# Edge sort: the Vector engine's rank scan, constants and per-part sums moved from SBUF to PSUM

A Trainium2 kernel in raw Bass, reviewed for correctness before it was run.

## The reference

~~~python
import numpy as np
import jax
import jax.numpy as jnp
def _softmax(x, axis=-1):
    return jax.nn.softmax(x, axis=axis)
def _gelu(x):
    return jax.nn.gelu(x, approximate=True)
def _silu(x):
    return jax.nn.silu(x)
def _sigmoid(x):
    return jax.nn.sigmoid(x)
def _layernorm(x, axis=-1, eps=1e-05):
    m = jnp.mean(x, axis=axis, keepdims=True)
    v = jnp.var(x, axis=axis, keepdims=True)
    return (x - m) / jnp.sqrt(v + eps)
def _scatter_add(tgt, idx, src, axis=0):
    return tgt.at[idx].add(src)
def _segment_sum(src, seg, n):
    return jax.ops.segment_sum(src, seg, n)
kernel_name = 'mk_gnn_resnorm_d4_gnn_r16_93faec'
def setup_inputs(seed: int=0):
    np.random.seed(seed)
    _w = jnp.asarray
    def _rec_inputs():
        import jax
        import jax.numpy as jnp
        _gk = jax.random.key(seed)
        x = -0.0003713 + 1 * jax.random.normal(jax.random.fold_in(_gk, 1), (6250, 128), jnp.float32)
        src = jax.random.randint(jax.random.fold_in(_gk, 2), (100000,), 0, 6250, jnp.int32)
        dst = jax.random.randint(jax.random.fold_in(_gk, 3), (100000,), 0, 6250, jnp.int32)
        _o = jnp.argsort(dst, stable=True)
        src = src[_o]
        dst = dst[_o]
        edge_attr_16 = 0.000254156 + 0.999948 * jax.random.normal(jax.random.fold_in(_gk, 12), (100000, 16), jnp.float32)
        edge_type_8 = jax.random.randint(jax.random.fold_in(_gk, 14), (100000,), 0, 8, jnp.int32)
        edge_weight1 = jax.random.uniform(jax.random.fold_in(_gk, 15), (100000, 1), jnp.float32, 0.0, 1)
        return (x, src, dst, edge_attr_16, edge_type_8, edge_weight1)
    x, src, dst, edge_attr_16, edge_type_8, edge_weight1 = _rec_inputs()
    def _L0_gnn_setup():
        import jax, jax.numpy as jnp
        import numpy as np
        N_NODES = 6250
        N_EDGES = 100000
        D_IN = 128
        D_OUT = 128
        EPS = 1e-12
        key = jax.random.key(seed)
        k1, k2, k3, k4, k5 = jax.random.split(key, 5)
        x = jax.random.normal(k1, (N_NODES, D_IN), dtype=jnp.float32)
        edge_index = jax.random.randint(k2, (2, N_EDGES), 0, N_NODES, dtype=jnp.int64)
        s = 1.0 / np.sqrt(D_IN)
        W_l = jax.random.uniform(k3, (D_IN, D_OUT), jnp.float32, -s, s)
        b_l = jax.random.uniform(k4, (D_OUT,), jnp.float32, -s, s)
        W_r = jax.random.uniform(k5, (D_IN, D_OUT), jnp.float32, -s, s)
        return {'x': x, 'edge_index': edge_index, 'W_l': W_l, 'b_l': b_l, 'W_r': W_r}
    _L0_gnn_all = _L0_gnn_setup()
    _L0_gnn_in = {k: v for k, v in _L0_gnn_all.items() if k in ('W_l', 'b_l', 'W_r')}
    del _L0_gnn_all
    def _L1_gnn_setup():
        import jax, jax.numpy as jnp
        import numpy as np
        N_NODES = 3125
        N_EDGES = 100000
        IN_FEAT = 128
        OUT_FEAT = 128
        NUM_RELS = 8
        key = jax.random.key(seed)
        k1, k2, k3, k4, k5, k6, k7 = jax.random.split(key, 7)
        x = jax.random.normal(k1, (N_NODES, IN_FEAT), dtype=jnp.float32)
        norm = jax.random.uniform(k2, (N_EDGES, 1), dtype=jnp.float32)
        src = jax.random.randint(k3, (N_EDGES,), 0, N_NODES)
        dst = jax.random.randint(k4, (N_EDGES,), 0, N_NODES)
        rel_type = jax.random.randint(k5, (N_EDGES,), 0, NUM_RELS)
        gain = float(np.sqrt(2.0))
        bound = gain * float(np.sqrt(6.0 / (IN_FEAT + OUT_FEAT)))
        weight = jax.random.uniform(k6, (NUM_RELS, IN_FEAT, OUT_FEAT), dtype=jnp.float32, minval=-bound, maxval=bound)
        bias = jax.random.uniform(k7, (OUT_FEAT,), dtype=jnp.float32, minval=-0.1, maxval=0.1)
        return {'x': x, 'norm': norm, 'weight': weight, 'bias': bias, 'src': src, 'dst': dst, 'rel_type': rel_type}
    _L1_gnn_all = _L1_gnn_setup()
    _L1_gnn_in = {k: v for k, v in _L1_gnn_all.items() if k in ('weight', 'bias')}
    del _L1_gnn_all
    def _L2_gnn_setup():
        import jax, jax.numpy as jnp
        import numpy as np
        N = 6250
        E = 100000
        ANN = 128
        HID = 128
        S = ANN + HID
        L = 5
        MLP_H = 256
        OUT = 128
        def _forward(x, edge_index, W, w_ih, w_hh, b_ih, b_hh, l0_w, l0_b, l1_w, l1_b):
            n = x.shape[0]
            s = W.shape[-1]
            src, dst = (edge_index[0], edge_index[1])
            h = jnp.pad(x, ((0, 0), (0, s - x.shape[-1])))
            def step(h, Wl):
                m = h @ Wl
                agg = jax.ops.segment_sum(m[src], dst, num_segments=n)
                gi = agg @ w_ih.T + b_ih
                gh = h @ w_hh.T + b_hh
                ir, iz, in_ = jnp.split(gi, 3, axis=-1)
                hr, hz, hn = jnp.split(gh, 3, axis=-1)
                r = jax.nn.sigmoid(ir + hr)
                z = jax.nn.sigmoid(iz + hz)
                ng = jnp.tanh(in_ + r * hn)
                h_new = (1.0 - z) * ng + z * h
                return (h_new, None)
            h, _ = jax.lax.scan(step, h, W)
            cat = jnp.concatenate([h, x], axis=-1)
            y = jax.nn.relu(cat @ l0_w.T + l0_b)
            y = jax.nn.relu(y @ l1_w.T + l1_b)
            return y
        key = jax.random.key(seed)
        ks = jax.random.split(key, 12)
        sc = 0.05
        return {'x': jax.random.normal(ks[0], (N, ANN), dtype=jnp.float32), 'edge_index': jax.random.randint(ks[1], (2, E), 0, N, dtype=jnp.int64), 'W': jax.random.normal(ks[2], (L, S, S), dtype=jnp.float32) * sc, 'w_ih': jax.random.normal(ks[3], (3 * S, S), dtype=jnp.float32) * sc, 'w_hh': jax.random.normal(ks[4], (3 * S, S), dtype=jnp.float32) * sc, 'b_ih': jax.random.normal(ks[5], (3 * S,), dtype=jnp.float32) * sc, 'b_hh': jax.random.normal(ks[6], (3 * S,), dtype=jnp.float32) * sc, 'l0_w': jax.random.normal(ks[7], (MLP_H, S + ANN), dtype=jnp.float32) * sc, 'l0_b': jax.random.normal(ks[8], (MLP_H,), dtype=jnp.float32) * sc, 'l1_w': jax.random.normal(ks[9], (OUT, MLP_H), dtype=jnp.float32) * sc, 'l1_b': jax.random.normal(ks[10], (OUT,), dtype=jnp.float32) * sc}
    _L2_gnn_all = _L2_gnn_setup()
    _L2_gnn_in = {k: v for k, v in _L2_gnn_all.items() if k in ('W', 'w_ih', 'w_hh', 'b_ih', 'b_hh', 'l0_w', 'l0_b', 'l1_w', 'l1_b')}
    del _L2_gnn_all
    def _L3_gnn_setup():
        import jax, jax.numpy as jnp
        import numpy as np
        N = 3125
        E = 50000
        D = 128
        DE = 16
        key = jax.random.key(seed)
        ks = jax.random.split(key, 12)
        def lin(k, fan_in, fan_out):
            bound = 1.0 / np.sqrt(fan_in)
            kw, kb = jax.random.split(k)
            W = jax.random.uniform(kw, (fan_in, fan_out), jnp.float32, -bound, bound)
            b = jax.random.uniform(kb, (fan_out,), jnp.float32, -bound, bound)
            return (W, b)
        x = jax.random.normal(ks[0], (N, D), jnp.float32)
        edge_index = jax.random.randint(ks[1], (2, E), 0, N, jnp.int64)
        edge_attr = jax.random.normal(ks[2], (E, DE), jnp.float32)
        eW1, eb1 = lin(ks[3], 2 * D + DE, D)
        eW2, eb2 = lin(ks[4], D, D)
        nW1, nb1 = lin(ks[5], 2 * D, D)
        nW2, nb2 = lin(ks[6], D, D)
        return {'x': x, 'edge_index': edge_index, 'edge_attr': edge_attr, 'eW1': eW1, 'eb1': eb1, 'eW2': eW2, 'eb2': eb2, 'nW1': nW1, 'nb1': nb1, 'nW2': nW2, 'nb2': nb2}
    _L3_gnn_all = _L3_gnn_setup()
    _L3_gnn_in = {k: v for k, v in _L3_gnn_all.items() if k in ('eW1', 'eb1', 'eW2', 'eb2', 'nW1', 'nb1', 'nW2', 'nb2')}
    del _L3_gnn_all
    return {'x': x, 'src': src, 'dst': dst, 'edge_attr_16': edge_attr_16, 'edge_type_8': edge_type_8, 'edge_weight1': edge_weight1, 'L0_gnn_W_l': _L0_gnn_in['W_l'], 'L0_gnn_b_l': _L0_gnn_in['b_l'], 'L0_gnn_W_r': _L0_gnn_in['W_r'], 'L1_gnn_weight': _L1_gnn_in['weight'], 'L1_gnn_bias': _L1_gnn_in['bias'], 'L2_gnn_W': _L2_gnn_in['W'], 'L2_gnn_w_ih': _L2_gnn_in['w_ih'], 'L2_gnn_w_hh': _L2_gnn_in['w_hh'], 'L2_gnn_b_ih': _L2_gnn_in['b_ih'], 'L2_gnn_b_hh': _L2_gnn_in['b_hh'], 'L2_gnn_l0_w': _L2_gnn_in['l0_w'], 'L2_gnn_l0_b': _L2_gnn_in['l0_b'], 'L2_gnn_l1_w': _L2_gnn_in['l1_w'], 'L2_gnn_l1_b': _L2_gnn_in['l1_b'], 'L3_gnn_eW1': _L3_gnn_in['eW1'], 'L3_gnn_eb1': _L3_gnn_in['eb1'], 'L3_gnn_eW2': _L3_gnn_in['eW2'], 'L3_gnn_eb2': _L3_gnn_in['eb2'], 'L3_gnn_nW1': _L3_gnn_in['nW1'], 'L3_gnn_nb1': _L3_gnn_in['nb1'], 'L3_gnn_nW2': _L3_gnn_in['nW2'], 'L3_gnn_nb2': _L3_gnn_in['nb2']}
def reference(x, src, dst, edge_attr_16, edge_type_8, edge_weight1, L0_gnn_W_l, L0_gnn_b_l, L0_gnn_W_r, L1_gnn_weight, L1_gnn_bias, L2_gnn_W, L2_gnn_w_ih, L2_gnn_w_hh, L2_gnn_b_ih, L2_gnn_b_hh, L2_gnn_l0_w, L2_gnn_l0_b, L2_gnn_l1_w, L2_gnn_l1_b, L3_gnn_eW1, L3_gnn_eb1, L3_gnn_eW2, L3_gnn_eb2, L3_gnn_nW1, L3_gnn_nb1, L3_gnn_nW2, L3_gnn_nb2):
    import jax
    import jax.numpy as jnp
    def _L0_gnn_ref(x, edge_index, W_l, b_l, W_r):
        import jax, jax.numpy as jnp
        import numpy as np
        N_NODES = 6250
        N_EDGES = 100000
        D_IN = 128
        D_OUT = 128
        EPS = 1e-12
        n = x.shape[0]
        src = edge_index[0]
        dst = edge_index[1]
        msg = x[src]
        summed = jax.ops.segment_sum(msg, dst, num_segments=n)
        cnt = jax.ops.segment_sum(jnp.ones((msg.shape[0],), x.dtype), dst, num_segments=n)
        mean = summed / jnp.maximum(cnt, 1.0)[:, None]
        out = mean @ W_l + b_l + x @ W_r
        norm = jnp.sqrt(jnp.sum(out * out, axis=-1, keepdims=True))
        return out / jnp.maximum(norm, EPS)
    def _L1_gnn_ref(x, norm, weight, bias, src, dst, rel_type):
        import jax, jax.numpy as jnp
        import numpy as np
        N_NODES = 3125
        N_EDGES = 100000
        IN_FEAT = 128
        OUT_FEAT = 128
        NUM_RELS = 8
        n_nodes = x.shape[0]
        hw = jnp.einsum('ni,rio->rno', x, weight)
        msg = hw[rel_type, src] * norm
        h = jax.ops.segment_sum(msg, dst, num_segments=n_nodes)
        h = jax.nn.relu(h + bias)
        return h
    def _L2_gnn_ref(x, edge_index, W, w_ih, w_hh, b_ih, b_hh, l0_w, l0_b, l1_w, l1_b):
        import jax, jax.numpy as jnp
        import numpy as np
        N = 6250
        E = 100000
        ANN = 128
        HID = 128
        S = ANN + HID
        L = 5
        MLP_H = 256
        OUT = 128
        def _forward(x, edge_index, W, w_ih, w_hh, b_ih, b_hh, l0_w, l0_b, l1_w, l1_b):
            n = x.shape[0]
            s = W.shape[-1]
            src, dst = (edge_index[0], edge_index[1])
            h = jnp.pad(x, ((0, 0), (0, s - x.shape[-1])))
            def step(h, Wl):
                m = h @ Wl
                agg = jax.ops.segment_sum(m[src], dst, num_segments=n)
                gi = agg @ w_ih.T + b_ih
                gh = h @ w_hh.T + b_hh
                ir, iz, in_ = jnp.split(gi, 3, axis=-1)
                hr, hz, hn = jnp.split(gh, 3, axis=-1)
                r = jax.nn.sigmoid(ir + hr)
                z = jax.nn.sigmoid(iz + hz)
                ng = jnp.tanh(in_ + r * hn)
                h_new = (1.0 - z) * ng + z * h
                return (h_new, None)
            h, _ = jax.lax.scan(step, h, W)
            cat = jnp.concatenate([h, x], axis=-1)
            y = jax.nn.relu(cat @ l0_w.T + l0_b)
            y = jax.nn.relu(y @ l1_w.T + l1_b)
            return y
        return _forward(x, edge_index, W, w_ih, w_hh, b_ih, b_hh, l0_w, l0_b, l1_w, l1_b)
    def _L3_gnn_ref(x, edge_index, edge_attr, eW1, eb1, eW2, eb2, nW1, nb1, nW2, nb2):
        import jax, jax.numpy as jnp
        import numpy as np
        N = 3125
        E = 50000
        D = 128
        DE = 16
        row, col = (edge_index[0], edge_index[1])
        edge_input = jnp.concatenate([x[row], x[col], edge_attr], axis=-1)
        h = jax.nn.silu(edge_input @ eW1 + eb1)
        m_ij = jax.nn.silu(h @ eW2 + eb2)
        agg = jax.ops.segment_sum(m_ij, row, num_segments=x.shape[0])
        node_input = jnp.concatenate([x, agg], axis=-1)
        update = jax.nn.silu(node_input @ nW1 + nb1) @ nW2 + nb2
        return x + update
    edge_index = jnp.stack([src, dst])
    x = _layernorm(x + _L0_gnn_ref(x, edge_index, L0_gnn_W_l, L0_gnn_b_l, L0_gnn_W_r), axis=-1)
    x = _layernorm(x + _L1_gnn_ref(x, edge_weight1, L1_gnn_weight, L1_gnn_bias, src, dst, edge_type_8), axis=-1)
    x = _layernorm(x + _L2_gnn_ref(x, edge_index, L2_gnn_W, L2_gnn_w_ih, L2_gnn_w_hh, L2_gnn_b_ih, L2_gnn_b_hh, L2_gnn_l0_w, L2_gnn_l0_b, L2_gnn_l1_w, L2_gnn_l1_b), axis=-1)
    x = _layernorm(x + _L3_gnn_ref(x, edge_index, edge_attr_16, L3_gnn_eW1, L3_gnn_eb1, L3_gnn_eW2, L3_gnn_eb2, L3_gnn_nW1, L3_gnn_nb1, L3_gnn_nW2, L3_gnn_nb2), axis=-1)
    return x
_drawn_inputs = setup_inputs
def setup_inputs(seed=0):
    import zlib
    import numpy as np
    out = dict(_drawn_inputs(seed))
    spreads = {}
    factors = {'edge_attr_16': 8.0, 'L2_gnn_l0_b': 3.191, 'L3_gnn_eb1': 8.0, 'L3_gnn_nb1': 8.0}
    for name, (base, spread) in spreads.items():
        noise = np.random.default_rng([zlib.crc32(name.encode()), seed]).standard_normal(out[name].shape)
        drawn = base * np.exp(spread * noise) if base else spread * noise
        out[name] = jnp.asarray(drawn.astype(out[name].dtype))
    for name, factor in factors.items():
        out[name] = (out[name] * factor).astype(out[name].dtype)
    return out
~~~

## The kernel before

This version passed the check below.

Parts that the change does not touch are left out, as marked.

~~~python
from contextlib import ExitStack
import concourse.bass as bass
from concourse import mybir
F32 = mybir.dt.float32
I32 = mybir.dt.int32
ALU = mybir.AluOpType
ACT = mybir.ActivationFunctionType
AX = mybir.AxisListType
D = 128
LANES = 125
TILES = 50
NODES = LANES * TILES
PAIRS = TILES // 2
PAIR = 2 * LANES
EDGES = 100000
RELS = 8
ATTR = 16
SLOT = 128
WIDE = TILES * SLOT
COLS = 784
PART = 112
PART_ENDS = [32, *range(PART, 784 + 1, PART)]
PARTS = len(PART_ENDS)
SPARES = SLOT * COLS - EDGES
FULL_LANES, LAST_EDGES = EDGES // COLS, EDGES % COLS
SPLIT = 112
HALF = 4
GROUP = 16
RING = 32
CHUNKS = -(-((EDGES + TILES * (SLOT - 1)) // SLOT) // RING) * RING
TURNS = CHUNKS // RING
AHEAD = 3
PITCH = CHUNKS + HALF
assert (PITCH - CHUNKS) * SLOT >= SPARES
ONEHOTS = 4
CREDIT = 8
LAG = 3
DEEP = 16
FETCH = 8
LOADED = 8
TILE_COLS = 8
REC1 = 4
REC2 = 2 + ATTR
REC_LATE = REC2 + 1
LATE = 448
LATE_LAYER, LATE_ROUND, LATE_LAST = 66, 66, 52
assert 2 * LATE_LAYER + 4 * LATE_ROUND + LATE_LAST == LATE
STATE = 2 * D
GATES = 3 * STATE
LN_EPS = 1e-5
NORM_EPS = 1e-12
# ... lines 52 to 76 left out
        if i is not None or off >= 0:
            eng.wait_ge(sem, self.number(i, off) * per + per)
def semaphores(nc, c):
    made = []
    def clear():
        nc.clear_and_free_semaphores(made)
        nc.all_engine_barrier()
    def sem(name):
        made.append(nc.alloc_semaphore(name))
        return made[-1]
    c.callback(clear)
    return sem
def tables(nc, c):
    def dram(name, shape, dt=F32):
        return nc.dram_tensor(f"{name}_table", shape, dt, kind="Internal").ap()
    return dict(
        slots1=dram("slots1", (SLOT * PITCH, REC1)),
        slots2=dram("slots2", (SLOT * PITCH, REC2)),
        chunk_tile1=dram("chunk_tile1", (SLOT * TILE_COLS,), I32),
        chunk_tile2=dram("chunk_tile2", (SLOT * TILE_COLS,), I32),
        x2=dram("x2", (NODES, D)),
        rel=dram("rel", (NODES * RELS, D)),
        state=[dram("state0", (NODES, STATE)), dram("state1", (NODES, STATE))],
        late=dram("late", (SLOT, LATE * REC_LATE)),
        xcol=dram("xcol", (NODES, D)),
    )
def sort_edges(nc, K, T, scattered, src, dst, edge_attr, edge_type, edge_weight):
    with ExitStack() as c:
        def sb(name, shape, dt=F32):
            return c.enter_context(nc.sbuf_tensor(name, shape, dt))
        sem = semaphores(nc, c)
        L, C = SLOT, COLS
        FIVE = 5
        SIGNED = 25
        OVER = -(-(1 << 16) // TILES)
        SC_RING, SC_HALF = 16, 8
        SC_TURNS = C // SC_RING
        TURN_ENDS = [end // SC_RING for end in PART_ENDS]
        NOW_TURNS = (C - LATE) // SC_RING
        LAST_TURNS = 3
        key_i = [sb("dst_i", [L, C], I32), sb("src_i", [L, C], I32)]
        type_i = sb("type_i", [L, C], I32)
        iota_i, chunk_i = sb("iota_i", [128, 128], I32), sb("chunk_i", [128, TILE_COLS], I32)
        tile_no_i, tile_no = sb("tile_no_i", [128, TILES + 1], I32), sb("tile_no", [128, TILES + 1])
        spare_i, spare, off_tile = sb("spare_i", [L, C], I32), sb("spare", [L, C]), sb("off_tile", [L, C])
        bucket = sb("bucket", [L, C])
        lane = [sb("dst_lane", [L, C]), sb("src_lane", [L, C])]
        row = [sb("dst_row", [L, C]), sb("src_row", [L, C])]
        tmp = sb("tmp", [L, C])
        tmp_i = sb("tmp_i", [L, C], I32)
        is_tile, rank = sb("is_tile", [L, FIVE, PART]), sb("rank", [L, FIVE, PART])
        found, slot_i = sb("found", [L, PART]), sb("slot_i", [L, PART], I32)
        slot_f, unused = sb("slot_f", [L, PART]), sb("unused", [L, FIVE, C])
        ones_c = sb("ones_c", [L, PART])
        norm = sb("norm", [L, C])
        rel_row = sb("rel_row", [L, C])
        attr = sb("attr", [L, C, ATTR])
        hist = sb("hist", [L, 128])
        total_i = sb("total_i", [128, TILES + 1], I32)
        chunks, size = sb("chunks", [128, TILES + 1]), sb("size", [128, TILES + 1])
        smaller, order = sb("smaller", [TILES, TILES]), sb("order", [128, TILES])
        below = sb("below", [L, TILES + 1 - SIGNED])
        edge_of = sb("edge_of", [128, TILES + 1])
        type_f = sb("type_f", [L, C])
        first, end, last = sb("first", [128, TILES]), sb("end", [128, TILES]), sb("last", [128, TILES])
        base = sb("base", [L, TILES])
        less = sb("less", [128, TILES, TILES])
        begun, ended = sb("begun", [128, TILE_COLS, TILES]), sb("ended", [128, TILE_COLS, TILES])
        tile_f, slot_t = sb("tile_f", [128, TILE_COLS]), sb("slot_t", [128, TILES])
        tile_i = [sb("tiles1_i", [128, TILE_COLS], I32), sb("tiles2_i", [128, TILE_COLS], I32)]
        fill2 = sb("fill2", [128, CHUNKS // 8, REC2])
        late_all = sb("late_all", [L, LATE, REC_LATE])
        signs = late_all[:].rearrange("p c w -> p (c w)")[:, 0:FIVE * C].rearrange("p (n c) -> p n c", n=FIVE)
        row_stage = sb("row_stage", [L, SC_RING], I32)
        rec1_stage, rec2_stage = sb("rec1_stage", [L, SC_RING, REC1]), sb("rec2_stage", [L, SC_RING, REC2])
        count_ps = c.enter_context(nc.psum_tensor("count_ps", [128, 2, 256], F32))
        first_ps = c.enter_context(nc.psum_tensor("first_ps", [128, 512], F32))[:, 0:TILES]
        made, cast = sem("const_made"), sem("const_cast")
        key_in, rest_in, attr_in = [sem("dst_in"), sem("src_in")], sem("rest_in"), sem("attr_in")
        rel_made, hist_set, bucketed, below_ok = sem("rel_made"), sem("hist_set"), sem("bucketed"), sem("below_ok")
        smaller_ok, first_ok = sem("smaller_ok"), sem("first_ok")
        spares_made = sem("spares_made")
        filled, filled1, filled2 = sem("filled"), sem("filled1"), sem("filled2")
        step_s = sem("dve_step")
        hist_done, counted = sem("hist_done"), sem("counted")
        tile_done, tile_out = sem("tile_done"), sem("tile_out")
        rows_done = sem("rows_done")
        staged, stage_step = sem("staged"), sem("stage_step")
        late_made, late_out, rec_in = sem("late_made"), sem("late_out"), sem("rec_in")
        block = c.enter_context(nc.Block())
        def lanes_of(a):
            whole = a[0:FULL_LANES * C].rearrange("(p c) -> p c", c=C)
            return whole, a[FULL_LANES * C:EDGES].rearrange("(p c) -> p c", p=1)
        @block.sync
        def _(sp):
            def load(t, a, done):
                whole, rest = lanes_of(a)
                sp.dma_start(t[FULL_LANES:L, LAST_EDGES:C],
                             a[0:C - LAST_EDGES].rearrange("(p c) -> p c", p=1)).then_inc(done, 16)
                sp.dma_start(t[0:SPLIT, :], whole[0:SPLIT]).then_inc(done, 16)
                sp.dma_start(t[SPLIT:FULL_LANES, :], whole[SPLIT:FULL_LANES]).then_inc(done, 16)
                sp.dma_start(t[FULL_LANES:L, 0:LAST_EDGES], rest).then_inc(done, 16)
            load(key_i[0], dst, key_in[0])
            load(key_i[1], src, key_in[1])
            load(type_i, edge_type, rest_in)
            load(norm, edge_weight.rearrange("e o -> (e o)"), rest_in)
            whole = edge_attr[0:FULL_LANES * C, :].rearrange("(p c) k -> p (c k)", c=C)
            flat = attr[:].rearrange("p c k -> p (c k)")
            sp.dma_start(flat[0:SPLIT, :], whole[0:SPLIT]).then_inc(attr_in, 16)
            sp.dma_start(flat[SPLIT:FULL_LANES, :], whole[SPLIT:FULL_LANES]).then_inc(attr_in, 16)
            sp.dma_start(flat[FULL_LANES:L, 0:LAST_EDGES * ATTR],
                         edge_attr[FULL_LANES * C:EDGES, :].rearrange("(p c) k -> p (c k)", p=1)).then_inc(attr_in, 16)
            sp.dma_start(flat[FULL_LANES:L, LAST_EDGES * ATTR:C * ATTR],
                         edge_attr[0:C - LAST_EDGES, :].rearrange("(p c) k -> p (c k)", p=1)).then_inc(attr_in, 16)
            sp.wait_ge(filled, 2)
            sp.dma_start(T["slots1"].rearrange("(p q) w -> p (q w)", p=128)[:, 0:CHUNKS * REC1],
                         K["rec"][:, 0:CHUNKS, :].rearrange("p q w -> p (q w)")).then_inc(filled1, 16)
            sp.wait_ge(filled, 4)
            slots2 = T["slots2"].rearrange("(p q) w -> p (q w)", p=128)
            wide = CHUNKS // 8 * REC2
            for e in range(8):
                sp.dma_start(slots2[:, e * wide:(e + 1) * wide], fill2[:].rearrange("p q w -> p (q w)"))\
                    .then_inc(filled2, 16)
            for k in range(2):
                sp.wait_ge(tile_done, k + 1)
                sp.dma_start(T[f"chunk_tile{k + 1}"].rearrange("(p j) -> p j", p=128), tile_i[k][:])\
                    .then_inc(tile_out, 16)
# ... lines 204 to 265 left out
        def _(act):
            def stage(i, h, turn, second):
# ... lines 268 to 271 left out
                if second:
                    act.copy(rec2_stage[:, s, 0].bitcast(I32), key_i[0][:, cols]).then_inc(stage_step, 1)
                    act.copy(rec2_stage[:, s, 1], lane[1][:, cols]).then_inc(stage_step, 1)
                    act.copy(rec2_stage[:, s, 2:REC2], attr[:, cols, :]).then_inc(stage_step, 1)
                else:
                    act.copy(rec1_stage[:, s, 0].bitcast(I32), key_i[1][:, cols]).then_inc(stage_step, 1)
                    act.copy(rec1_stage[:, s, 1], lane[0][:, cols]).then_inc(stage_step, 1)
                    act.copy(rec1_stage[:, s, 2].bitcast(I32), rel_row[:, cols]).then_inc(stage_step, 1)
                    act.copy(rec1_stage[:, s, 3], norm[:, cols]).then_inc(stage_step, 1)
                act.copy(row_stage[:, s], row[1 if second else 0][:, cols]).then_inc(staged, 1)
            def put_late():
                act.wait_ge(rows_done, 2 * PARTS)
                late = slice(C - LATE, C)
                act.copy(late_all[:, :, 0].bitcast(I32), key_i[0][:, late]).then_inc(late_made, 1)
                act.copy(late_all[:, :, 1], lane[1][:, late]).then_inc(late_made, 1)
                act.copy(late_all[:, :, 2:REC2], attr[:, late, :]).then_inc(late_made, 1)
                act.copy(late_all[:, :, REC2].bitcast(I32), row[1][:, late]).then_inc(late_made, 1)
            def signs_of(k):
                act.wait_ge(bucketed, k + 1)
                for t in range(SIGNED, TILES + 1):
                    n = t - SIGNED
                    if n >= FIVE:
                        act.wait_ge(below_ok, n - FIVE + 1)
                    act.activation(signs[:, n % FIVE, :], bucket[:], ACT.Sign, bias=edge_of[:, t:t + 1],
                                   accum_out=below[:, n:n + 1]).then_inc(below_ok, 1)
            signs_of(0)
            act.wait_ge(key_in[1], 64)
            act.wait_ge(rest_in, 128)
            act.wait_ge(rel_made, 3)
            act.wait_ge(rows_done, 1)
            for h in range(2):
                stage(0, h, None, False)
            for q in range(PARTS):
                act.wait_ge(rows_done, q + 1)
                for i in range(TURN_ENDS[q - 1] if q else 1, TURN_ENDS[q]):
                    for h in range(2):
                        stage(i, h, i, False)
            act.wait_ge(attr_in, 64)
            for q in range(PARTS):
                low, high = TURN_ENDS[q - 1] if q else 0, min(NOW_TURNS, TURN_ENDS[q])
                if low >= high:
                    continue
                act.wait_ge(rows_done, PARTS + q + 1)
                ends = [NOW_TURNS - LAST_TURNS, NOW_TURNS] if high == NOW_TURNS else [high]
                for end in ends:
                    for i in range(low, end):
                        for h in range(2):
                            stage(i, h, i + SC_TURNS, True)
                    if end == NOW_TURNS - LAST_TURNS:
                        put_late()
                    low = end
        @block.tensor
        def _(pe):
            pe.wait_ge(made, 10)
            pe.wait_ge(hist_set, 1)
            for k in range(2):
                pe.wait_ge(hist_done, k + 1)
                pe.matmul(count_ps[:, 1, 0:TILES], K["ones"][:], hist[:, 0:TILES], start=True, stop=True)
                pe.matmul(count_ps[:, 1, TILES:TILES + 1], hist[:], K["ones"][:, 0:1], start=True, stop=True)
                pe.matmul(count_ps[:, 0, 0:TILES], K["before"][:], hist[:, 0:TILES], start=True, stop=True)\
                    .then_inc(counted, 1)
                pe.wait_ge(smaller_ok, k + 1)
                pe.matmul(first_ps, K["ones"][0:TILES, :], smaller[:], start=True, stop=True).then_inc(first_ok, 1)
        @block.vector
        def _(dve):
            step = Steps(dve, step_s)
            square, wide = [128, TILES, TILES], [128, TILE_COLS, TILES]
            numbers = K["iota_row"][:, 0:TILES]
            step(dve.memset(ones_c[:], 1.0))
            dve.wait_ge(spares_made, 1)
            step(dve.tensor_copy(tmp[:], spare_i[:]))
            step(dve.scalar_tensor_tensor(spare[:], tmp[:], float(CHUNKS * SLOT), tmp[:], ALU.is_ge, ALU.mult))
            step(dve.tensor_scalar(off_tile[:], spare[:], 0.0, float(SLOT), ALU.is_gt, ALU.mult))
            step(dve.tensor_scalar(tmp[:], spare[:], 0.0, -1.0, ALU.is_equal, ALU.mult))
            step(dve.tensor_tensor(spare[:], spare[:], tmp[:], ALU.add))
            dve.wait_ge(made, 4)
            step(dve.tensor_copy(K["iota_row"][:], iota_i[:]))
            step(dve.tensor_copy(tile_no[:], tile_no_i[:]))
            step(dve.tensor_scalar(edge_of[:], K["iota_row"][:, 0:TILES + 1], -1.0, 0.5, ALU.mult, ALU.add))
            for k in range(2):
                dve.wait_ge(key_in[k], 64)
                step(dve.tensor_scalar(tmp_i[:], key_i[k][:], float(OVER), None, ALU.mult))
                step(dve.tensor_scalar(tmp_i[:], tmp_i[:], 16, None, ALU.arith_shift_right))
                step(dve.scalar_tensor_tensor(bucket[:], tmp_i[:], -float(TILES), key_i[k][:], ALU.mult, ALU.add))
                step(dve.tensor_single_scalar(tmp[:], bucket[:], 0.0, ALU.is_lt))
                step(dve.scalar_tensor_tensor(bucket[:], tmp[:], float(TILES), bucket[:], ALU.mult, ALU.add))
                step(dve.tensor_tensor(bucket[:], bucket[:], off_tile[:], ALU.max))
                if k == 0:
                    dve.sem_inc(bucketed, 1)
                for t in range((SIGNED if k == 0 else TILES) // FIVE):
                    for n in range(FIVE):
                        col = slice(t * FIVE + n, t * FIVE + n + 1)
                        ins = dve.tensor_scalar(unused[:, n, :], bucket[:], K["iota_row"][0:L, col], 0.0,
                                                ALU.is_equal, ALU.add, accum_out=hist[:, col])
                    step(ins)
                if k == 0:
                    dve.wait_ge(below_ok, TILES + 1 - SIGNED)
                    step(dve.tensor_tensor(hist[:, SIGNED:TILES], below[:, 0:TILES - SIGNED],
                                           below[:, 1:TILES - SIGNED + 1], ALU.subtract))
                    step(dve.tensor_single_scalar(hist[:, SIGNED:TILES], hist[:, SIGNED:TILES], 0.5, ALU.mult))
                dve.sem_inc(hist_done, 1)
                step(dve.tensor_tensor(lane[k][:], tmp_i[:], tmp[:], ALU.subtract))
                dve.wait_ge(counted, k + 1)
                step(dve.tensor_scalar(total_i[:], count_ps[:, 1, 0:TILES + 1], float(SLOT - 1), None, ALU.add))
                step(dve.tensor_scalar(total_i[:], total_i[:], 7, None, ALU.arith_shift_right))
                step(dve.tensor_copy(chunks[:], total_i[:]))
                step(dve.scalar_tensor_tensor(size[:], chunks[:], float(SLOT), tile_no[:], ALU.mult, ALU.add))
                step(dve.tensor_scalar(smaller[:], size[0:TILES, 0:TILES], size[0:TILES, TILES:TILES + 1],
                                       chunks[0:TILES, TILES:TILES + 1], ALU.is_gt, ALU.mult))
                dve.sem_inc(smaller_ok, 1)
                step(dve.tensor_copy(base[:], count_ps[:, 0, 0:TILES]))
                dve.wait_ge(first_ok, k + 1)
                step(dve.scalar_tensor_tensor(base[:], first_ps, float(SLOT), base[:], ALU.mult, ALU.add))
                def tables_of_tiles():
                    if k == 0:
                        step(dve.tensor_copy(K["chunk_no"][:], chunk_i[:]))
                    step(dve.tensor_copy(first[:], first_ps))
                    step(dve.tensor_tensor(less[:], size[:, None, 0:TILES].to_broadcast(square),
                                           size[:, 0:TILES, None].to_broadcast(square), ALU.is_lt))
                    step(dve.tensor_reduce(order[:], less[:], AX.X, ALU.add))
                    step(dve.tensor_tensor(end[:], first[:], chunks[:, 0:TILES], ALU.add))
                    step(dve.tensor_scalar(last[:], order[:], float(TILES - 1), float(1 << 20),
                                           ALU.is_equal, ALU.mult))
                    step(dve.tensor_tensor(end[:], end[:], last[:], ALU.add))
                    number = K["chunk_no"][:, :, None].to_broadcast(wide)
                    step(dve.tensor_tensor(begun[:], first[:, None, :].to_broadcast(wide), number, ALU.is_le))
                    step(dve.tensor_tensor(ended[:], end[:, None, :].to_broadcast(wide), number, ALU.is_le))
                    step(dve.tensor_tensor(begun[:], begun[:], ended[:], ALU.subtract))
                    step(dve.tensor_tensor(begun[:], begun[:], numbers[:, None, :].to_broadcast(wide), ALU.mult))
                    step(dve.tensor_reduce(tile_f[:], begun[:], AX.X, ALU.add))
                    step(dve.tensor_single_scalar(tile_i[k][:], tile_f[:], float(SLOT), ALU.mult))
                    dve.sem_inc(tile_done, 1)
                    step(dve.tensor_tensor(less[:], order[:, None, :].to_broadcast(square),
                                           numbers[:, :, None].to_broadcast(square), ALU.is_equal))
                    step(dve.tensor_tensor(less[:], less[:], numbers[:, None, :].to_broadcast(square), ALU.mult))
                    step(dve.tensor_reduce(slot_t[:], less[:], AX.X, ALU.add))
                    step(dve.tensor_copy(K[f"slot_tile{k + 1}"][:], slot_t[0:1, :]))
                    step(dve.tensor_single_scalar(K[f"slot_col{k + 1}"][:], slot_t[0:1, :], float(SLOT), ALU.mult))
                for q in range(PARTS):
                    low, high = PART_ENDS[q - 1] if q else 0, PART_ENDS[q]
                    cols, wide_q = slice(low, high), high - low
                    part = [L, FIVE, wide_q]
                    mine, at_rank = is_tile[:, :, 0:wide_q], rank[:, :, 0:wide_q]
                    step(dve.tensor_copy(row[k][:, cols], spare[:, cols]))
                    for t in range(TILES // FIVE):
                        tiles = slice(t * FIVE, t * FIVE + FIVE)
                        step(dve.tensor_tensor(mine, bucket[:, None, cols].to_broadcast(part),
                                               K["iota_row"][0:L, tiles][:, :, None].to_broadcast(part),
                                               ALU.is_equal))
                        for n in range(FIVE):
                            ins = dve.tensor_tensor_scan(at_rank[:, n, :], ones_c[:, 0:wide_q], mine[:, n, :],
                                                         base[:, t * FIVE + n:t * FIVE + n + 1], ALU.mult, ALU.add)
                        step(ins)
                        dve.tensor_copy(base[:, tiles], at_rank[:, :, wide_q - 1])
                        step(dve.tensor_tensor(mine, mine, at_rank, ALU.mult))
                        step(dve.tensor_reduce(found[:, 0:wide_q], mine.rearrange("p n c -> p c n"), AX.X, ALU.add))
                        step(dve.tensor_tensor(row[k][:, cols], row[k][:, cols], found[:, 0:wide_q], ALU.add))
                    step(dve.tensor_copy(tmp_i[:, cols], row[k][:, cols]))
                    step(dve.tensor_scalar(slot_i[:, 0:wide_q], tmp_i[:, cols], 7, None, ALU.arith_shift_right))
                    step(dve.tensor_scalar(tmp_i[:, cols], tmp_i[:, cols], SLOT - 1, None, ALU.bitwise_and))
                    step(dve.tensor_copy(slot_f[:, 0:wide_q], slot_i[:, 0:wide_q]))
                    step(dve.tensor_copy(tmp[:, cols], tmp_i[:, cols]))
                    step(dve.scalar_tensor_tensor(row[k][:, cols], tmp[:, cols], float(PITCH), slot_f[:, 0:wide_q],
                                                  ALU.mult, ALU.add))
                    dve.sem_inc(rows_done, 1)
                    if q == 1:
                        tables_of_tiles()
def held(eng, value, low, high):
    return bass.RuntimeValue.of_register_unchecked(eng.to_reg(value)).with_bounds(min_val=low, max_val=high)
class Turn:
    def __init__(self, eng, rnd, i, rounds=1):
        self.eng, self.i = eng, i
        self.first = i if isinstance(i, int) else None
        total = rounds * (TURNS + 2)
        turn, two, pair = rnd * TURNS + i, rnd * TILES + 2 * i, rnd * PAIRS + i
        if not isinstance(turn, int):
            turn, two, pair = (held(eng, v, 0, k * total) for v, k in ((turn, 1), (two, 2), (pair, 1)))
        self.turn, self.two, self.pair = turn, two, pair
    def chunks(self, more=0):
        return self.first is None or self.first * RING + more < CHUNKS
    def has(self, b, back=0):
        return self.first is None or 0 <= 2 * self.first + b - LAG - back < TILES
    def place(self, b, back=0):
        return self.two + (b - LAG - back)
    def place_in_round(self, b, back=0):
        return 2 * self.i + (b - LAG - back)
    def half(self, h):
        return self.turn * (2 * GROUP // HALF) + h
    def chunk(self, r):
        return self.turn * RING + r
    def column(self, r, n):
        return bass.ds(self.i * RING + r, n)
def turns(eng, rnd, body, rounds=1):
    for i in range(3):
        body(Turn(eng, rnd, i, rounds))
    with eng.Fori(3, TURNS - 1) as i:
        body(Turn(eng, rnd, i, rounds))
    body(Turn(eng, rnd, TURNS - 1, rounds))
    body(Turn(eng, rnd, TURNS, rounds))
def numbers_of(nc, eng, kind, table, at, n, high):
    _, values = nc.values_load_multi_w_load_instructions(
        table[0:1, bass.ds(at, n)], engines=[kind], min_val=0, max_val=high,
        skip_runtime_bounds_check_because="the sort on the chip makes only numbers of the 50 tiles")
    return values
PE, DVE, ACTE, SPE = (mybir.EngineType.PE, mybir.EngineType.DVE, mybir.EngineType.Activation, mybir.EngineType.SP)
# ... lines 477 to 494 left out
def gather_rows(pool, K, S, table, width, word, rnd):
    for c in range(CHUNKS):
# ... lines 497 to 499 left out
        pool.indirect_dma_start(
            out=K["rows"][:, r, 0:width], out_offset=None, in_=table,
            in_offset=bass.IndirectOffsetOnAxis(ap=K["rec"][:, c, word:word + 1].bitcast(I32), axis=0))\
            .then_inc(S.row_in[r // HALF], 16)
class Late:
# ... lines 505 to 513 left out
    def scatter(self, pool, n, nth):
        pool.wait_ge(self.loaded, 16 * nth)
        for c in range(n):
            pool.indirect_dma_start(
                out=self.T["slots2"],
                out_offset=bass.IndirectOffsetOnAxis(ap=self.K["late_rec"][:, c, REC2:REC_LATE].bitcast(I32), axis=0),
                in_=self.K["late_rec"][:, c, 0:REC2], in_offset=None).then_inc(self.done, 16)
def sum_half(pe, K, S, prod, turn, h, width, by_row, scaled=None):
# ... lines 522 to 538 left out
def build_onehots(dve, K, S, q, cols):
    dve.tensor_tensor(K["onehot"][:, q], K["iota_row"][:, None, 0:LANES].to_broadcast([128, HALF, LANES]),
                      K["rec"][:, cols, 1:2].to_broadcast([128, HALF, LANES]), ALU.is_equal).then_inc(S.onehot, 1)
def build_first(dve, K, S):
    for q in range(AHEAD):
# ... lines 544 to 552 left out
def phase(nc, name):
    c = ExitStack()
    def sb(n, shape, dt=F32):
        return c.enter_context(nc.sbuf_tensor(f"{name}_{n}", shape, dt))
# ... lines 557 to 559 left out
    def bank(n):
        return c.enter_context(nc.psum_tensor(f"{name}_{n}", [128, 512], F32))
# ... lines 562 to 585 left out
def layer0(nc, K, T, late, x, w_l, b_l, w_r, rel_weight):
    c, sb, sem, bank = phase(nc, "l0")
    with c:
# ... lines 589 to 600 left out
        S = GatherSems(sem, "g")
# ... lines 602 to 607 left out
        x1t_ps_ok, x1t_ok, rel_ps_ok, rel_ok, stored = (
            sem(n) for n in ("x1t_ps_ok", "x1t_ok", "rel_ps_ok", "rel_ok", "stored"))
        block = c.enter_context(nc.Block())
        agg, state = K["agg"], K["state"]
        ahalves = halves_of(agg)
        FIRST = D // 2 + 1
# ... lines 614 to 800 left out
def layer1(nc, K, T, late, bias, w_ih, w_hh, b_ih, b_hh, l0_w, l1_w):
    c, sb, sem, bank = phase(nc, "l1")
    with c:
# ... lines 804 to 809 left out
        S = GatherSems(sem, "g")
# ... lines 811 to 813 left out
        x2_ok, tr_ok, kept, stored = sem("x2_ok"), sem("tr_ok"), sem("kept"), [sem("stored0"), sem("stored1")]
        block = c.enter_context(nc.Block())
        agg, state = K["agg"], K["state"]
        def sums(col):
            return agg[0:LANES, bass.ds(col, D)]
        @block.sync
        def _(sp):
            sp.dma_start(bias_all[:], bias.rearrange("(a f) -> a f", a=1).to_broadcast([LANES, D]))\
                .then_inc(loaded, 16)
            state_rows = T["state"][0].rearrange("(p t) w -> p t w", p=LANES)
# ... lines 824 to 827 left out
            for q in range(5):
                tiles = slice(q * TILES // 5, (q + 1) * TILES // 5)
                sp.dma_start(state_rows[:, tiles, D:STATE], zero_rows[:]).then_inc(zeroed, 16)
            def body(turn):
                for b in range(2):
# ... lines 833 to 915 left out
def layer2(nc, K, T, late, w, l0_b, l1_b, e_w1, e_b1, rounds):
    c, sb, sem, bank = phase(nc, "l2")
    with c:
# ... lines 919 to 929 left out
        S = GatherSems(sem, "g")
# ... lines 931 to 941 left out
        x3_kept, col_out = sem("x3_kept"), [sem("col_out0"), sem("col_out1")]
        block = c.enter_context(nc.Block())
        state, agg = halves_of(K["state"]), halves_of(K["agg"])
        w_comb, w_hh = K["w_comb"], K["w_hh_t"]
# ... lines 946 to 950 left out
        LAST = rounds - 1
        STORED = 16 * PAIRS
# ... lines 953 to 955 left out
        def _(sp):
            with nc.allow_non_contiguous_dma(reason="a few biases by partition"):
                sp.dma_start(b0[:], l0_b.rearrange("(q p) -> p q", p=128)).then_inc(loaded, 16)
            sp.dma_start(b1[:], l1_b.rearrange("(a f) -> a f", a=1).to_broadcast([LANES, D])).then_inc(loaded, 16)
            for k in range(2):
                sp.dma_start(w_edge[:, k, :], e_w1[k * D:(k + 1) * D, :]).then_inc(loaded, 16)
# ... lines 962 to 1250 left out
def edge_mlp(nc, K, T, late, row_in, e_w1, e_w2, e_b2, n_w1, n_b1, n_w2, n_b2, out):
    c, sb, sem, bank = phase(nc, "l3")
    with c:
        HALVES = CHUNKS // HALF
        W = HALF * D
        LEAD = 2
        NODE_LAG = 4
        K["chunk_col2"] = sb("chunk_col2", [1, CHUNKS], I32)
        w_attr = sb("w_attr", [HALF * REC2, W])
        w2, b2 = sb("w2", [D, D]), sb("b2", [128, D])
# ... lines 1261 to 1281 left out
        x4_ok, stored = sem("x4_ok"), [sem("stored0"), sem("stored1")]
        block = c.enter_context(nc.Block())
        source_rows = K["agg"][0:LANES, 0:WIDE]
        x3_rows, x3t = K["agg"][0:LANES, WIDE:2 * WIDE], K["state"][:, WIDE:2 * WIDE]
# ... lines 1286 to 1299 left out
        def _(sp):
            table = T["slots2"].rearrange("(p q) w -> p q w", p=128)
            out_rows = out.rearrange("(p t) f -> p t f", p=LANES)
            STORE_LAG = NODE_LAG + 3
# ... lines 1304 to 1324 left out
            sp.dma_start(w2[:], e_w2).then_inc(loaded, 16)
            sp.dma_start(b2[:], e_b2.rearrange("(a f) -> a f", a=1).to_broadcast([128, D])).then_inc(loaded, 16)
            for k in range(2):
                sp.dma_start(w1n[:, k, :], n_w1[k * D:(k + 1) * D, :]).then_inc(loaded, 16)
            sp.dma_start(w2n[:], n_w2).then_inc(loaded, 16)
            sp.dma_start(b1n[:], n_b1.rearrange("(p a) -> p a", a=1)).then_inc(loaded, 16)
            sp.dma_start(b2n[:], n_b2.rearrange("(a f) -> a f", a=1).to_broadcast([LANES, D])).then_inc(loaded, 16)
            for block in range(DEEP // LOADED, HALVES // LOADED):
                load(block)
# ... lines 1334 to 1341 left out
        def _(pool):
            for half in range(HALVES):
# ... lines 1344 to 1348 left out
                for k in range(HALF):
                    pool.indirect_dma_start(
                        out=gathered[:, q, k * D:(k + 1) * D], out_offset=None, in_=T["xcol"],
                        in_offset=bass.IndirectOffsetOnAxis(ap=slots[:, half % DEEP, k, 0:1].bitcast(I32), axis=0))\
                        .then_inc(row_in[q], 16)
        @block.tensor
# ... lines 1355 to 1452 left out
        def _(dve):
            def step(i, off):
                if exists(i, off + 2):
                    q = (off + 2) % DEEP
                    wait_slots(dve, i, off + 2)
                    wait_half(dve, sum_ok, i, off + 2 - FETCH)
                    dve.tensor_tensor(onehot[:, q % FETCH], K["iota_row"][:, None, 0:LANES].to_broadcast([128, HALF, LANES]),
                                      slots[:, q, :, 1:2].to_broadcast([128, HALF, LANES]), ALU.is_equal)\
                        .then_inc(onehot_ok, 1)
                if exists(i, off):
# ... lines 1463 to 1467 left out
                if exists(i, off - 2):
                    wait_half(dve, msg_ps_ok, i, off - 2)
                    wait_half(dve, msg_ok, i, off - 3)
                    dve.tensor_tensor(pre2[:].rearrange("p (k f) -> p k f", k=HALF),
                                      msg_ps[:].rearrange("p (k f) -> p k f", k=HALF),
                                      b2[:, None, :].to_broadcast([128, HALF, D]), ALU.add).then_inc(pre2_ok, 1)
                if exists(i, off - 3):
                    cols = numbers_of(nc, dve, DVE, K["chunk_col2"], number(i, off - 3) * HALF, HALF,
# ... lines 1476 to 1505 left out
def gnn(nc, x, src, dst, edge_attr_16, edge_type_8, edge_weight1, L0_gnn_W_l, L0_gnn_b_l, L0_gnn_W_r,
# ... lines 1507 to 1509 left out
    with ExitStack() as c:
        K = {}
        def buffers(*specs):
            for name, shape, *dt in specs:
                K[name] = c.enter_context(nc.sbuf_tensor(name, shape, *(dt or [F32])))
        T = tables(nc, c)
        buffers(("ident", [128, 128]), ("iota_row", [128, 128]), ("ones", [128, 128]), ("before", [128, 128]),
                ("chunk_no", [128, TILE_COLS]), ("eps", [128, 1]), ("zeros", [128, 2 * SLOT]),
                ("rec", [128, CHUNKS + AHEAD * HALF, REC1]),
                ("chunk_col1", [1, CHUNKS], I32),
                ("slot_tile1", [1, TILES], I32), ("slot_col1", [1, TILES], I32),
                ("slot_tile2", [1, TILES], I32), ("slot_col2", [1, TILES], I32),
                ("late_rec", [128, max(LATE_LAYER, LATE_ROUND), REC_LATE]))
        def sems(name, n):
            return [c.enter_context(nc.semaphore(f"{name}{r}")) for r in range(n)]
# ... lines 1525 to 1527 left out
        with ExitStack() as g:
            def scoped(*specs):
                for name, shape, *dt in specs:
                    K[name] = g.enter_context(nc.sbuf_tensor(name, shape, *(dt or [F32])))
# ... lines 1532 to 1540 left out
_INS = ["x", "src", "dst", "edge_attr_16", "edge_type_8", "edge_weight1", "L0_gnn_W_l", "L0_gnn_b_l", "L0_gnn_W_r",
# ... lines 1542 to 1544 left out
_OUTS = [((NODES, D), "float32")]
def kernel(**inputs):
# ... lines 1547 to 1552 left out
    for name in _INS:
        a = _np.ascontiguousarray(inputs[name])
        arrays[f"in_{name}_dram"] = a
        args.append(nc.dram_tensor(f"in_{name}_dram", a.shape, _mybir.dt.from_np(a.dtype), kind="ExternalInput").ap())
    for i, (shape, dtype) in enumerate(_OUTS):
        dt = _mybir.dt.from_np(_np.dtype(dtype))
        args.append(nc.dram_tensor(f"out_{i}_dram", shape, dt, kind="ExternalOutput").ap())
# ... lines 1560 to 1564 left out
~~~

## The change

The rank pass of `sort_edges` runs many Vector instructions whose operands all lie in SBUF. The change puts the scan output `rank`, the constant `ones_c`, the partial sum `found` and a copy of the tile numbers, `tile_row`, into PSUM banks that the sort leaves free. Each changed Vector instruction with two tensor inputs then takes one tensor from SBUF and one from PSUM, so it needs less of the SBUF read interface that GpSimd shares, and some SBUF is freed. The arithmetic and the order of the steps are meant to stay as they were.

~~~diff
--- before.py
+++ after.py
@@ -123,12 +123,10 @@
         lane = [sb("dst_lane", [L, C]), sb("src_lane", [L, C])]
         row = [sb("dst_row", [L, C]), sb("src_row", [L, C])]
         tmp = sb("tmp", [L, C])
         tmp_i = sb("tmp_i", [L, C], I32)
-        is_tile, rank = sb("is_tile", [L, FIVE, PART]), sb("rank", [L, FIVE, PART])
-        found, slot_i = sb("found", [L, PART]), sb("slot_i", [L, PART], I32)
+        is_tile, slot_i = sb("is_tile", [L, FIVE, PART]), sb("slot_i", [L, PART], I32)
         slot_f, unused = sb("slot_f", [L, PART]), sb("unused", [L, FIVE, C])
-        ones_c = sb("ones_c", [L, PART])
         norm = sb("norm", [L, C])
         rel_row = sb("rel_row", [L, C])
         attr = sb("attr", [L, C, ATTR])
         hist = sb("hist", [L, 128])
@@ -149,8 +147,11 @@
         signs = late_all[:].rearrange("p c w -> p (c w)")[:, 0:FIVE * C].rearrange("p (n c) -> p n c", n=FIVE)
         row_stage = sb("row_stage", [L, SC_RING], I32)
         rec1_stage, rec2_stage = sb("rec1_stage", [L, SC_RING, REC1]), sb("rec2_stage", [L, SC_RING, REC2])
         count_ps = c.enter_context(nc.psum_tensor("count_ps", [128, 2, 256], F32))
+        rank = c.enter_context(nc.psum_tensor("rank", [128, 8, SLOT], F32))[0:L, 0:FIVE, 0:PART]
+        fixed = c.enter_context(nc.psum_tensor("fixed", [128, 4, SLOT], F32))
+        tile_row, ones_c, found = fixed[0:L, 0, :], fixed[0:L, 1, 0:PART], fixed[0:L, 2, 0:PART]
         first_ps = c.enter_context(nc.psum_tensor("first_ps", [128, 512], F32))[:, 0:TILES]
         made, cast = sem("const_made"), sem("const_cast")
         key_in, rest_in, attr_in = [sem("dst_in"), sem("src_in")], sem("rest_in"), sem("attr_in")
         rel_made, hist_set, bucketed, below_ok = sem("rel_made"), sem("hist_set"), sem("bucketed"), sem("below_ok")
@@ -336,9 +337,10 @@
         def _(dve):
             step = Steps(dve, step_s)
             square, wide = [128, TILES, TILES], [128, TILE_COLS, TILES]
             numbers = K["iota_row"][:, 0:TILES]
-            step(dve.memset(ones_c[:], 1.0))
+            step(dve.memset(ones_c, 1.0))
+            step(dve.tensor_copy(tile_row, K["iota_row"][0:L, :]))
             dve.wait_ge(spares_made, 1)
             step(dve.tensor_copy(tmp[:], spare_i[:]))
             step(dve.scalar_tensor_tensor(spare[:], tmp[:], float(CHUNKS * SLOT), tmp[:], ALU.is_ge, ALU.mult))
             step(dve.tensor_scalar(off_tile[:], spare[:], 0.0, float(SLOT), ALU.is_gt, ALU.mult))
@@ -415,9 +417,9 @@
                     step(dve.tensor_copy(row[k][:, cols], spare[:, cols]))
                     for t in range(TILES // FIVE):
                         tiles = slice(t * FIVE, t * FIVE + FIVE)
                         step(dve.tensor_tensor(mine, bucket[:, None, cols].to_broadcast(part),
-                                               K["iota_row"][0:L, tiles][:, :, None].to_broadcast(part),
+                                               tile_row[:, tiles][:, :, None].to_broadcast(part),
                                                ALU.is_equal))
                         for n in range(FIVE):
                             ins = dve.tensor_tensor_scan(at_rank[:, n, :], ones_c[:, 0:wide_q], mine[:, n, :],
                                                          base[:, t * FIVE + n:t * FIVE + n + 1], ALU.mult, ALU.add)
~~~

## The check

The check is the build for the chip, then a run in the instruction-level simulator with its race detector on. The run must end, and the outputs must be finite and agree with the reference within bounds. The ways it can end:

A. it passes
B. a data race: two accesses to the same memory (SBUF, PSUM or DRAM) that nothing orders, a PSUM bank conflict among them
C. a semaphore race: a wait that different increments can meet, or an increment or clear that is not ordered with a wait and can change what the wait sees
D. deadlock or hang: instructions wait on each other for ever, whether the build finds the cycle, the simulator stops, or the run times out
E. NaN or inf turns up in an output or on the way
F. wrong values: finite, but they differ from the reference by more than the check allows
G. a read of memory that was never written or still holds another tile's data, or an access out of bounds
H. the build refuses the kernel: no space, an operand or instruction that the hardware rules do not allow, or a check of the builder such as low-precision accumulation
I. the chip stops the program with an error

## The review, before the run

**Least trusted place: how `tile_row` is filled.** The Vector block now begins with `step(dve.memset(ones_c, 1.0))` and then `step(dve.tensor_copy(tile_row, K["iota_row"][0:L, :]))`.

The only visible write of `K["iota_row"]` comes later in the same block: `dve.wait_ge(made, 4)` and then `step(dve.tensor_copy(K["iota_row"][:], iota_i[:]))`. The Vector stream is in order and `step` chains the instructions, so the copy to `tile_row` always runs before that write.

`K["iota_row"]` is a plain SBUF buffer that `gnn` allocates. `sort_edges` fills it from GpSimd's `iota_i`, and no visible code writes it earlier. The 128 columns that `tile_row` copies have therefore never been written, and `tile_row` is not refreshed afterwards. This is a wrong program order on one engine, so no race detector needs to see it.

**What follows if the run is not stopped there.**
- The simulator's unwritten memory is NaN, so `tile_row` is NaN.
- `is_equal` of `bucket` against NaN gives 0, so `mine` is all zero, `rank` stays at `base` and `found` is 0.
- For a real edge `spare` is -1, so `row` is -1. The shift gives -1 and the mask gives 127, so the row becomes 127·PITCH − 1.
- Every real edge lands on one spare row and the slots keep their fill. The aggregates are then wrong but probably finite, because the compare swallows the NaN.

The end would be F only if no check stopped the run first. The existing code takes care not to read unwritten bytes: `hist` is waited on through `hist_set` even though the matmul uses all 128 of its columns, and the last lane's tail is loaded with real edges. That suggests the run objects at the read itself.

**PSUM space.** `count_ps` takes 2 KiB (one bank), `rank` 8·128·4 = 4 KiB (two banks), `fixed` 2 KiB (one) and `first_ps` one. That is five of eight. Safe.

**PSUM inputs per Vector instruction.** The Trainium skill's PSUM page allows a Vector instruction only one tensor input from PSUM. Each changed instruction keeps to it:
- The compare takes `bucket` (SBUF) and `tile_row`.
- The scan takes `ones_c` (PSUM) and `mine` (SBUF), with its pointer scalar `base` in SBUF.
- The product takes `mine` and `at_rank`.
- The sum takes `row` and `found`.

**PSUM writes.** All are fp32, so the four-byte write rule holds.

**Bank crossing.** `rank[:, 4]` starts the second bank, and each scan writes at most 112 columns of a 128-column row, so no single scan crosses. The product and the copy into `base` read both banks from the Vector engine. The skill's Advanced Engine Details page says one instruction may read several banks.

**Bank conflicts.** PE writes only `count_ps` and `first_ps`. `rank` and `fixed` are touched by the Vector engine alone, and the visible ScalarE code touches no PSUM. No two engines meet in a bank of `rank` or `fixed`. The `counted` and `first_ok` orderings are unchanged.

**Semaphores.** One extra `step` adds one increment and its own later wait on `dve_step`. `made`, `hist_done`, `rows_done`, `below_ok` and `smaller_ok` keep their counts.

**Reuse inside the loop.** `mine`, `rank` and `found` are rewritten only after a later `step`, as before. The unstepped copy of `base` still precedes at least four stepped instructions before the next scan.

**Shapes.** `tile_row[:, tiles][:, :, None]` gives [128, 5, 1], broadcast to [128, 5, wide_q]. `found` and `ones_c` are 112 wide, which covers the largest part: the ends 32, 112, 224 and on to 784 give at most 112. The dropped `[:]` on `ones_c` suits a view that is already sliced.

**Numerics.** Base plus rank and the tile numbers are small integers, exact in fp32 in PSUM as in SBUF.

Every concern is closed except the read of `K["iota_row"]` ahead of its only write.

Chances: A 3%, B 2%, C 1%, D 1%, E 26%, F 19%, G 45%, H 2%, I 1%.

Forecast: G

## The result

The version read memory that it had not written, or went out of bounds.

~~~text
RuntimeError: Attempt to read data for sbuf tensor iota_row (id: 7) accessed memory that's uninitialized
~~~

## The repair

A later version passed the same check. Against the failing version:

~~~diff
--- before.py
+++ after.py
@@ -333,27 +333,27 @@
                     .then_inc(counted, 1)
                 pe.wait_ge(smaller_ok, k + 1)
                 pe.matmul(first_ps, K["ones"][0:TILES, :], smaller[:], start=True, stop=True).then_inc(first_ok, 1)
         @block.vector
         def _(dve):
             step = Steps(dve, step_s)
             square, wide = [128, TILES, TILES], [128, TILE_COLS, TILES]
             numbers = K["iota_row"][:, 0:TILES]
             step(dve.memset(ones_c, 1.0))
-            step(dve.tensor_copy(tile_row, K["iota_row"][0:L, :]))
             dve.wait_ge(spares_made, 1)
             step(dve.tensor_copy(tmp[:], spare_i[:]))
             step(dve.scalar_tensor_tensor(spare[:], tmp[:], float(CHUNKS * SLOT), tmp[:], ALU.is_ge, ALU.mult))
             step(dve.tensor_scalar(off_tile[:], spare[:], 0.0, float(SLOT), ALU.is_gt, ALU.mult))
             step(dve.tensor_scalar(tmp[:], spare[:], 0.0, -1.0, ALU.is_equal, ALU.mult))
             step(dve.tensor_tensor(spare[:], spare[:], tmp[:], ALU.add))
             dve.wait_ge(made, 4)
             step(dve.tensor_copy(K["iota_row"][:], iota_i[:]))
+            step(dve.tensor_copy(tile_row, K["iota_row"][0:L, :]))
             step(dve.tensor_copy(tile_no[:], tile_no_i[:]))
             step(dve.tensor_scalar(edge_of[:], K["iota_row"][:, 0:TILES + 1], -1.0, 0.5, ALU.mult, ALU.add))
             for k in range(2):
                 dve.wait_ge(key_in[k], 64)
                 step(dve.tensor_scalar(tmp_i[:], key_i[k][:], float(OVER), None, ALU.mult))
                 step(dve.tensor_scalar(tmp_i[:], tmp_i[:], 16, None, ALU.arith_shift_right))
                 step(dve.scalar_tensor_tensor(bucket[:], tmp_i[:], -float(TILES), key_i[k][:], ALU.mult, ALU.add))
                 step(dve.tensor_single_scalar(tmp[:], bucket[:], 0.0, ALU.is_lt))
                 step(dve.scalar_tensor_tensor(bucket[:], tmp[:], float(TILES), bucket[:], ALU.mult, ALU.add))
~~~

## Which parts matter

Each of these was run through the same check:

- only the part of the repair at lines 342 to 342 (from `step(dve.tensor_copy(tile_row, K["iota_row"][0:L, :]))`) of the failing version: read memory that it had not written, or went out of bounds ("RuntimeError: Attempt to read data for psum tensor fixed (id: 3) accessed memory that's uninitialized")
- only the part of the repair at lines 351 to 351 (from `step(dve.tensor_copy(tile_no[:], tile_no_i[:]))`) of the failing version: read memory that it had not written, or went out of bounds, as before

## Why

**The lines at fault.** The Vector block of `sort_edges` opens with these two instructions:

- `step(dve.memset(ones_c, 1.0))`
- `step(dve.tensor_copy(tile_row, K["iota_row"][0:L, :]))`

The second reads all 128 columns of `K["iota_row"]` on 128 partitions. The only write of that buffer in the printed code stands eight statements further down the same block, after a wait for the integer source:

- `dve.wait_ge(made, 4)`
- `step(dve.tensor_copy(K["iota_row"][:], iota_i[:]))`

**How the message comes about.** `gnn` allocates `iota_row` as a bare SBUF buffer, `("iota_row", [128, 128])`, and allocation stores nothing in it. Both copies are Vector instructions in one stream, and the stream reaches the read first. No wait on `made` stands before it, and one there would not have been enough. The wait for `made` at 4 guards the integer source, while the fp32 table is made later by the Vector engine itself. The simulator refuses the read and names the SBUF tensor `iota_row`. The run stops there, so the NaN and wrong-value consequences never get the chance to appear.

**What the repair does.** It deletes the early copy at line 342 and puts the same copy directly after the instruction that fills `iota_row`, as the new line before `step(dve.tensor_copy(tile_no[:], tile_no_i[:]))`. The order is then `made`, `iota_row`, `tile_row`, and the first compare on `tile_row` comes much later, in the rank pass. This is a cure: `tile_row` now receives the tile numbers.

**What the part runs decide.** The two halves are needed together.

- With only the deletion, the complaint moves to the PSUM tensor `fixed`. Of its three views, `ones_c` is still set by the memset, and `found` is written by `tensor_reduce` before it is added to `row`. Row 0, `tile_row`, has no writer left, and the compare reads it. This run also shows that the copy at line 342 was the read of `iota_row` that the tool refused.
- With only the added copy, the early read is still there and the run fails as before.

The repair has no other lines. The move of `rank`, `ones_c` and `found` to PSUM stays in the version that passes, so the bank layout, the one PSUM input per instruction and the dropped `[:]` were not at fault.

**What is not settled.** No run shows the values the failing version would have produced with the read check off. The review's account of rows at 127·PITCH − 1 is arithmetic on the code (not run).

## On a chip

Yes, by the code: the chip would copy whatever bytes that SBUF range held into `tile_row` and never refresh it, so the compares, ranks and slot rows would be wrong unless those bytes happened to be the right numbers. Nothing shown says what the range would hold, and no chip run is shown.

## The review in hindsight

The review named the fault and the letter. The deciding step was setting the new copy against the only visible write of its source: "The Vector stream is in order and `step` chains the instructions, so the copy to `tile_row` always runs before that write." It also noted that `gnn` allocates the buffer and that no visible code writes it earlier, which left the omitted lines as the one way out. The part runs bear this out.

The weaker step was the choice between G, E and F. G got 45%, with E at 26% and F at 19%, and the support was indirect: that existing code loads the last lane's tail and waits on `hist_set` "suggests the run objects at the read itself". The inference came out right, but such care alone does not say whether the run objects at the read or at a NaN that comes of it. The trace through `spare`, the shift and the mask gave a reasoned picture of what lies behind the read, but the run stopped before any of it.

## What to carry to other kernels

When a change adds a cached copy of a table, find the instruction that fills the table and check that the copy comes after it and is ordered behind it by a wait or an explicit drain, not merely near other setup code. The Trainium skill's VectorE page reports stale reads between consecutive Vector instructions with no semaphore, so place in one engine's stream is not enough by itself. Waiting for a raw source is not enough where the same engine still has to convert it. When such a copy is moved, check both ends: the source must be written before it, and the destination must still have a writer before its first reader, as the two part runs showed.
